# Attention layers: row mask applied in the GpSimd normalisation, value halves summed in PSUM for the 32-wide heads, and reordered vector-engine steps

A Trainium2 kernel in raw Bass, reviewed for correctness before it was run.

## The reference

~~~python
import numpy as np
import jax
import jax.numpy as jnp
def _softmax(x, axis=-1):
    return jax.nn.softmax(x, axis=axis)
def _gelu(x):
    return jax.nn.gelu(x, approximate=True)
def _silu(x):
    return jax.nn.silu(x)
def _sigmoid(x):
    return jax.nn.sigmoid(x)
def _layernorm(x, axis=-1, eps=1e-05):
    m = jnp.mean(x, axis=axis, keepdims=True)
    v = jnp.var(x, axis=axis, keepdims=True)
    return (x - m) / jnp.sqrt(v + eps)
def _scatter_add(tgt, idx, src, axis=0):
    return tgt.at[idx].add(src)
def _segment_sum(src, seg, n):
    return jax.ops.segment_sum(src, seg, n)
kernel_name = 'mk_adj_resnorm_d2_adj_r2_83e2f4'
def setup_inputs(seed: int=0):
    np.random.seed(seed)
    _w = jnp.asarray
    def _rec_inputs():
        import jax
        import jax.numpy as jnp
        _gk = jax.random.key(seed)
        x = -0.0001538 + 1 * jax.random.normal(jax.random.fold_in(_gk, 1), (16, 512, 384), jnp.float32)
        _a = jax.random.bernoulli(jax.random.fold_in(_gk, 2), 0.0078125, (16, 512, 512))
        _a = jnp.logical_or(_a, jnp.swapaxes(_a, -1, -2))
        _a = jnp.logical_or(_a, jnp.eye(512, dtype=bool))
        _af = _a.astype(jnp.float32)
        _af = _af * jax.random.uniform(jax.random.fold_in(_gk, 3), (16, 512, 512), jnp.float32, 0.05, 5.06092)
        adj = _af
        return (x, adj)
    x, adj = _rec_inputs()
    def _L0_gnn_setup():
        import jax, jax.numpy as jnp
        import numpy as np
        D_MODEL = 384
        NHEADS = 8
        D_FF = 1536
        B, N = (8, 512)
        EPS = 1e-06
        def _rmsnorm(x, alpha, gamma):
            x = x * jax.lax.rsqrt(jnp.mean(x * x, axis=-1, keepdims=True) + EPS)
            return alpha * x + gamma
        key = jax.random.key(seed)
        ks = jax.random.split(key, 10)
        d, f = (D_MODEL, D_FF)
        s = 1.0 / np.sqrt(d)
        inp = {'x': jax.random.normal(ks[0], (B, N, d), dtype=jnp.float32), 'attn_bias': jax.random.normal(ks[1], (B, N, N), dtype=jnp.float32), 'wq': jax.random.normal(ks[2], (d, d), dtype=jnp.float32) * s, 'bq': jnp.zeros((d,), jnp.float32), 'wk': jax.random.normal(ks[3], (d, d), dtype=jnp.float32) * s, 'bk': jnp.zeros((d,), jnp.float32), 'wv': jax.random.normal(ks[4], (d, d), dtype=jnp.float32) * s, 'bv': jnp.zeros((d,), jnp.float32), 'wo': jax.random.normal(ks[5], (d, d), dtype=jnp.float32) * s, 'bo': jnp.zeros((d,), jnp.float32), 'w1': jax.random.normal(ks[6], (d, f), dtype=jnp.float32) * s, 'b1': jnp.zeros((f,), jnp.float32), 'w2': jax.random.normal(ks[7], (f, d), dtype=jnp.float32) * (1.0 / np.sqrt(f)), 'b2': jnp.zeros((d,), jnp.float32), 'alpha1': jnp.ones((d,), jnp.float32), 'gamma1': jnp.ones((d,), jnp.float32), 'alpha2': jnp.ones((d,), jnp.float32), 'gamma2': jnp.ones((d,), jnp.float32)}
        return inp
    _L0_gnn_all = _L0_gnn_setup()
    _L0_gnn_in = {k: v for k, v in _L0_gnn_all.items() if k in ('wq', 'bq', 'wk', 'bk', 'wv', 'bv', 'wo', 'bo', 'w1', 'b1', 'w2', 'b2', 'alpha1', 'gamma1', 'alpha2', 'gamma2')}
    del _L0_gnn_all
    def _L1_gnn_setup():
        import jax, jax.numpy as jnp
        import numpy as np
        NUM_HEADS = 12
        HIDDEN = 384
        HEAD = HIDDEN // NUM_HEADS
        B, N = (16, 256)
        key = jax.random.key(seed)
        ks = jax.random.split(key, 9)
        s = 0.02
        return {'x': jax.random.normal(ks[0], (B, N, HIDDEN), jnp.float32), 'spatial_encoding': jax.random.normal(ks[1], (B, N, N), jnp.float32), 'edge_encoding': jax.random.normal(ks[2], (B, N, N), jnp.float32), 'Wq': jax.random.normal(ks[3], (HIDDEN, HIDDEN), jnp.float32) * s, 'Wk': jax.random.normal(ks[4], (HIDDEN, HIDDEN), jnp.float32) * s, 'Wv': jax.random.normal(ks[5], (HIDDEN, HIDDEN), jnp.float32) * s, 'bv': jax.random.normal(ks[6], (HIDDEN,), jnp.float32) * s, 'Wo': jax.random.normal(ks[7], (HIDDEN, HIDDEN), jnp.float32) * s, 'bo': jax.random.normal(ks[8], (HIDDEN,), jnp.float32) * s}
    _L1_gnn_all = _L1_gnn_setup()
    _L1_gnn_in = {k: v for k, v in _L1_gnn_all.items() if k in ('Wq', 'Wk', 'Wv', 'bv', 'Wo', 'bo')}
    del _L1_gnn_all
    return {'x': x, 'adj': adj, 'L0_gnn_wq': _L0_gnn_in['wq'], 'L0_gnn_bq': _L0_gnn_in['bq'], 'L0_gnn_wk': _L0_gnn_in['wk'], 'L0_gnn_bk': _L0_gnn_in['bk'], 'L0_gnn_wv': _L0_gnn_in['wv'], 'L0_gnn_bv': _L0_gnn_in['bv'], 'L0_gnn_wo': _L0_gnn_in['wo'], 'L0_gnn_bo': _L0_gnn_in['bo'], 'L0_gnn_w1': _L0_gnn_in['w1'], 'L0_gnn_b1': _L0_gnn_in['b1'], 'L0_gnn_w2': _L0_gnn_in['w2'], 'L0_gnn_b2': _L0_gnn_in['b2'], 'L0_gnn_alpha1': _L0_gnn_in['alpha1'], 'L0_gnn_gamma1': _L0_gnn_in['gamma1'], 'L0_gnn_alpha2': _L0_gnn_in['alpha2'], 'L0_gnn_gamma2': _L0_gnn_in['gamma2'], 'L1_gnn_Wq': _L1_gnn_in['Wq'], 'L1_gnn_Wk': _L1_gnn_in['Wk'], 'L1_gnn_Wv': _L1_gnn_in['Wv'], 'L1_gnn_bv': _L1_gnn_in['bv'], 'L1_gnn_Wo': _L1_gnn_in['Wo'], 'L1_gnn_bo': _L1_gnn_in['bo']}
def reference(x, adj, L0_gnn_wq, L0_gnn_bq, L0_gnn_wk, L0_gnn_bk, L0_gnn_wv, L0_gnn_bv, L0_gnn_wo, L0_gnn_bo, L0_gnn_w1, L0_gnn_b1, L0_gnn_w2, L0_gnn_b2, L0_gnn_alpha1, L0_gnn_gamma1, L0_gnn_alpha2, L0_gnn_gamma2, L1_gnn_Wq, L1_gnn_Wk, L1_gnn_Wv, L1_gnn_bv, L1_gnn_Wo, L1_gnn_bo):
    import jax
    import jax.numpy as jnp
    def _L0_gnn_ref(x, attn_bias, wq, bq, wk, bk, wv, bv, wo, bo, w1, b1, w2, b2, alpha1, gamma1, alpha2, gamma2):
        import jax, jax.numpy as jnp
        import numpy as np
        D_MODEL = 384
        NHEADS = 8
        D_FF = 1536
        B, N = (8, 512)
        EPS = 1e-06
        def _rmsnorm(x, alpha, gamma):
            x = x * jax.lax.rsqrt(jnp.mean(x * x, axis=-1, keepdims=True) + EPS)
            return alpha * x + gamma
        b, n, d = x.shape
        h = NHEADS
        dh = d // h
        scaling = dh ** (-0.5)
        def split_heads(t):
            return t.reshape(b, n, h, dh).transpose(0, 2, 1, 3)
        q = split_heads(x @ wq + bq)
        k = split_heads(x @ wk + bk)
        v = split_heads(x @ wv + bv)
        scores = jnp.einsum('bhqd,bhkd->bhqk', q, k) * scaling
        scores = scores + attn_bias[:, None, :, :]
        attn = jax.nn.softmax(scores, axis=-1)
        ctx = jnp.einsum('bhij,bhjd->bhid', attn, v)
        ctx = ctx.transpose(0, 2, 1, 3).reshape(b, n, d)
        attn_out = ctx @ wo + bo
        x = _rmsnorm(x + attn_out, alpha1, gamma1)
        ff = jax.nn.silu(x @ w1 + b1) @ w2 + b2
        x = _rmsnorm(x + ff, alpha2, gamma2)
        return x
    def _L1_gnn_ref(x, spatial_encoding, edge_encoding, Wq, Wk, Wv, bv, Wo, bo):
        import jax, jax.numpy as jnp
        import numpy as np
        NUM_HEADS = 12
        HIDDEN = 384
        HEAD = HIDDEN // NUM_HEADS
        B, N = (16, 256)
        b, n, h = x.shape
        scale = jnp.asarray(HIDDEN, x.dtype) ** (-0.5)
        q = (x @ Wq.T).reshape(b, n, NUM_HEADS, HEAD)
        k = (x @ Wk.T).reshape(b, n, NUM_HEADS, HEAD)
        v = (x @ Wv.T + bv).reshape(b, n, NUM_HEADS, HEAD)
        bias = (spatial_encoding + edge_encoding)[:, None]
        scores = jnp.einsum('bqhd,bkhd->bhqk', q, k) * scale + bias
        row_nonzero = jnp.any(scores != 0, axis=-1, keepdims=True)
        scores = jnp.where(row_nonzero, scores, -jnp.inf)
        p = jax.nn.softmax(scores, axis=-1)
        p = jnp.nan_to_num(p)
        out = jnp.einsum('bhqk,bkhd->bqhd', p, v).reshape(b, n, h)
        return out @ Wo.T + bo
    x = _layernorm(x + _L0_gnn_ref(x, adj, L0_gnn_wq, L0_gnn_bq, L0_gnn_wk, L0_gnn_bk, L0_gnn_wv, L0_gnn_bv, L0_gnn_wo, L0_gnn_bo, L0_gnn_w1, L0_gnn_b1, L0_gnn_w2, L0_gnn_b2, L0_gnn_alpha1, L0_gnn_gamma1, L0_gnn_alpha2, L0_gnn_gamma2), axis=-1)
    x = _layernorm(x + _L1_gnn_ref(x, adj, adj, L1_gnn_Wq, L1_gnn_Wk, L1_gnn_Wv, L1_gnn_bv, L1_gnn_Wo, L1_gnn_bo), axis=-1)
    return x
_drawn_inputs = setup_inputs
def setup_inputs(seed=0):
    import zlib
    import numpy as np
    out = dict(_drawn_inputs(seed))
    spreads = {'L0_gnn_bq': (0.0, 0.8),
     'L0_gnn_bk': (0.0, 0.8),
     'L0_gnn_bv': (0.0, 0.1),
     'L0_gnn_bo': (0.0, 0.1),
     'L0_gnn_b1': (0.0, 0.34),
     'L0_gnn_b2': (0.0, 0.1),
     'L0_gnn_alpha1': (1.0, 0.2),
     'L0_gnn_gamma1': (1.0, 0.2),
     'L0_gnn_alpha2': (1.0, 0.2),
     'L0_gnn_gamma2': (1.0, 0.2)}
    factors = {'L1_gnn_Wq': 8.0, 'L1_gnn_Wk': 8.0, 'L1_gnn_bv': 6.312, 'L1_gnn_bo': 2.998}
    for name, (base, spread) in spreads.items():
        noise = np.random.default_rng([zlib.crc32(name.encode()), seed]).standard_normal(out[name].shape)
        drawn = base * np.exp(spread * noise) if base else spread * noise
        out[name] = jnp.asarray(drawn.astype(out[name].dtype))
    for name, factor in factors.items():
        out[name] = (out[name] * factor).astype(out[name].dtype)
    return out
~~~

## The kernel before

This version passed the check below.

Parts that the change does not touch are left out, as marked.

~~~python
from contextlib import ExitStack
import concourse.bass as bass
from concourse import mybir
P = 128
ALU = mybir.AluOpType
ACT = mybir.ActivationFunctionType
AX = mybir.AxisListType
F32 = mybir.dt.float32
F32R = mybir.dt.float32r
RMS_EPS = 1e-6
LN_EPS = 1e-5
class Layer:
    def __init__(self, name, heads, dim, passes, adj_factor, rms, guard):
        self.name, self.H, self.dh, self.passes = name, heads, dim, passes
        self.adj_factor, self.rms, self.guard = adj_factor, rms, guard
        D = heads * dim
        self.rows = 2 * dim if passes == 2 else 4 * dim
        self.lo_at = 64 if dim > 32 else 32
        self.per_tile = 2 if dim > 32 else 4
        self.row_step = P // self.per_tile
        self.NT = heads // self.per_tile
        self.wo_pieces = [(h // self.per_tile, (h % self.per_tile) * self.row_step, dim, h * dim) for h in range(heads)]
        self.tile_dims = P // heads if passes == 2 else dim
        self.tile_heads = P // self.tile_dims
        if passes == 2:
            self.q_to = [(0, 0, 0), (1, 0, dim)]
            self.k_to = [(0, 1, 0), (1, 1, dim), (1, 2, 0), (0, 2, dim)]
        else:
            self.q_to = [(0, 0, 0), (0, 0, dim), (1, 0, 2 * dim), (1, 0, 3 * dim)]
            self.k_to = [(0, 1, 0), (1, 1, dim), (0, 1, 2 * dim), (1, 1, 3 * dim)]
        self.stacks = 1 + len({s for _, s, _ in self.k_to})
def attention_layer(nc, L, x, adj, w, ident_d, out):
    B, N, D = x.shape
    H, dh, NT, M3, QT = L.H, L.dh, L.NT, D // P, N // P
    SCALE = (float(dh) ** -0.5) if L.rms else (float(D) ** -0.5)
    q_scale = SCALE / L.adj_factor
    HALF = QT // 2
    XT, QK, VV, SS = 0, M3, M3 + 2 * M3, M3 + 2 * M3 + QT
    OO = SS + QT * H
    R = OO + QT
    RING = 3
    def prior(n):
        if n >= RING:
            return n - RING
        return max(m for m in range(R) if m % RING == n) - R
    n_copies = [16 * len(to) for to in (L.q_to, L.k_to)]
    PR = 6
    NR = 5
    with ExitStack() as ctx:
        def sb(name, shape, dt=F32):
            return ctx.enter_context(nc.sbuf_tensor(f"{L.name}_{name}", shape, dt))
        def sem(name):
            return ctx.enter_context(nc.semaphore(f"{L.name}_{name}"))
# ... lines 54 to 57 left out
        bv_row, bo_row = sb("bv_row", [P, D]), sb("bo_row", [P, D])
        al_row, ga_row = (sb("al_row", [P, D]), sb("ga_row", [P, D])) if L.rms else (None, None)
        ident = sb("ident", [P, P])
        minus_half = sb("minus_half", [P, QT])
# ... lines 62 to 73 left out
        v_f = sb("v_f", [P, 2, D])
        v_hl = sb("v_hl", [P, QT, H, 2 * L.lo_at], F32R)
        probs = sb("probs", [P, PR, N])
        neg_s = sb("neg_s", [P, NR, N])
        neg_max, row_sum, row_inv, row_keep = (sb(n, [P, 2, QT]) for n in ("neg_max", "row_sum", "row_inv", "row_keep"))
        pt_h, pt_l = sb("pt_h", [P, QT, N], F32R), sb("pt_l", [P, QT, N], F32R)
        ctx_lo = sb("ctx_lo", [dh, N])
        y = sb("y", [P, QT, D])
        stat = sb("stat", [P, QT, 6])
        mean_var = sb("mean_var", [P, QT, 2])
        spread, rstd = sb("spread", [P, QT]), sb("rstd", [P, QT])
        ring = ctx.enter_context(nc.psum_tensor(f"{L.name}_ring", [P, RING, N], F32))
        pt_ps = ctx.enter_context(nc.psum_tensor(f"{L.name}_pt_ps", [P, 2, QT, HALF * P], F32))
        pv_ps = ctx.enter_context(nc.psum_tensor(f"{L.name}_pv_ps", [P, N], F32))
        const_in, consts_set, w_hi, w_lo, bias_set = (sem(n) for n in ("const_in", "consts_set", "w_hi", "w_lo", "bias_set"))
        norm_begun, sum_begun = sem("norm_begun"), sem("sum_begun")
        x_loaded, adj_loaded, x_kept = sem("x_loaded"), sem("adj_loaded"), sem("x_kept")
        bank_full = sem("bank_full")
        xt_hi, xt_lo = sem("xt_hi"), sem("xt_lo")
        qk_hi, qk_lo = sem("qk_hi"), sem("qk_lo")
        q_copied, k_copied = sem("q_copied"), sem("k_copied")
        v_sum, v_hi, v_lo = sem("v_sum"), sem("v_hi"), sem("v_lo")
        k_summed, k_sum_hi, k_sum_split, score_sums, adj_summed, sums_tested = (
            sem(n) for n in ("k_summed", "k_sum_hi", "k_sum_split", "score_sums", "adj_summed", "sums_tested"))
        s_ready, p_exp, inv_made, inv_ready, p_norm = (sem(n) for n in ("s_ready", "p_exp", "inv_made", "inv_ready", "p_norm"))
        pt_full, pt_hi, pt_lo = sem("pt_full"), sem("pt_hi"), sem("pt_lo")
        pv_full, ctx_part, ctx_done = sem("pv_full"), sem("ctx_part"), sem("ctx_done")
        ctx_hi, ctx_lo_done = sem("ctx_hi"), sem("ctx_lo_done")
        y_bias, y_res, y_stat, spread_made, rstd_ready, y_scaled, y_ready, y_stored = (
            sem(n) for n in ("y_bias", "y_res", "y_stat", "spread_made", "rstd_ready", "y_scaled", "y_ready", "y_stored"))
        block = ctx.enter_context(nc.Block())
        def staged(ap, tiles):
            return ap.rearrange("p a b -> p (a b)")[:, 0:tiles * D].rearrange("p (a b) -> p a b", a=tiles)
        raw = {"wq": staged(probs[:, 0:3], M3), "wk": staged(probs[:, 3:6], M3), "wv": staged(y[:], M3),
               "wo": staged(ctx_f[:], NT)}
        by_head = lambda ap: ap.rearrange("p (h d) -> p h d", h=H)
        v_his = [v_hl[:, t, :, 0:dh] for t in range(QT)]
        v_los = [v_hl[:, t, :, L.lo_at:L.lo_at + dh] for t in range(QT)]
        n_const = 3 + len(L.wo_pieces) + 3 + (4 if L.rms else 0) + (1 if L.guard else 0)
        halves = [("wq", wq_h, wq_l), ("wk", wk_h, wk_l), ("wv", wv_h, wv_l), ("wo", wo_h, wo_l)]
        x_t = x.rearrange("b (t p) d -> b p t d", p=P)
        adj_t = adj.rearrange("b (t p) n -> b p t n", p=P)
        out_t = out.rearrange("b (t p) d -> b p t d", p=P)
        @block.sync
        def _(sp):
            sp.wait_ge(consts_set, 1)
            for name in ("wq", "wk", "wv"):
                sp.dma_start(raw[name], w[name].rearrange("(t p) n -> p t n", p=P)).then_inc(const_in, 16)
            for tile, row, n, r0 in L.wo_pieces:
                sp.dma_start(raw["wo"][row:row + n, tile, :], w["wo"][r0:r0 + n, :]).then_inc(const_in, 16)
            sp.dma_start(bv_row[:], w["bv"]).then_inc(const_in, 16)
            sp.dma_start(bo_row[:], w["bo"]).then_inc(const_in, 16)
# ... lines 126 to 135 left out
            sp.wait_ge(w_lo, len(halves))
            def batch(i, first, last):
                for m in range(M3):
                    for which, (to, done) in enumerate(((L.q_to, q_copied), (L.k_to, k_copied))):
# ... lines 140 to 155 left out
                if not last:
                    sp.wait_ge(bank_full, i * R + M3)
                    sp.wait_ge(x_kept, i * 16 + 16)
                    sp.dma_start(x_in[:], x_t[i + 1]).then_inc(x_loaded, 16)
                    sp.wait_ge(s_ready, i * (QT * H) + QT * H)
                    sp.dma_start(adj_sb[:], adj_t[i + 1]).then_inc(adj_loaded, 16)
            batch(0, True, False)
            with sp.Fori(1, B - 1) as i:
                batch(i, False, False)
            batch(B - 1, False, True)
            sp.wait_ge(y_ready, B * QT)
            sp.dma_start(out_t[B - 1], y[:]).then_inc(y_stored, 16)
            sp.wait_ge(y_stored, B * 16)
        @block.gpsimd
        def _(pool):
            pool.memset(ctx_f[:], 0.0).then_inc(consts_set, 1)
            pool.memset(v_hl[:].bitcast(F32), 0.0).then_inc(consts_set, 1)
            pool.memset(minus_half[:], -0.5).then_inc(consts_set, 1)
            if not L.rms:
                pool.memset(bq[:], 0.0).then_inc(consts_set, 1)
                pool.memset(bk[:], 0.0).then_inc(consts_set, 1)
            pool.wait_ge(consts_set, 3 if L.rms else 5)
            def pow_of(i):
                pool.wait_ge(spread_made, i + 1)
                pool.tensor_tensor(out=rstd[:], in0=spread[:], in1=minus_half[:], op=ALU.pow).then_inc(rstd_ready, 1)
            def batch(i, first):
                if not first:
                    pow_of(i - 1)
                for h in range(H):
                    for u in range(2):
                        pool.wait_ge(inv_ready, i * (2 * H) + (2 * h + u + 1))
                        pool.sem_inc(norm_begun, 1)
                        for t in (2 * u, 2 * u + 1):
                            place = probs[:, (QT * h + t) % PR]
                            pool.tensor_scalar(out=place, in0=place,
                                               scalar1=row_inv[:, h % 2, t:t + 1], scalar2=1.0,
                                               op0=ALU.mult, op1=ALU.mult).then_inc(p_norm, 1)
                    if h == H // 2:
                        pool.wait_ge(x_kept, i * 16 + 16)
                        for t in range(QT):
                            pool.tensor_tensor(out=y[:, t], in0=y[:, t], in1=bo_row[:], op=ALU.add).then_inc(y_bias, 1)
            batch(0, True)
            with pool.Fori(1, B) as i:
                batch(i, False)
            pow_of(B - 1)
        def split_by_act(act):
            act.wait_ge(const_in, 16 * n_const)
            for name, hi, lo in halves:
                act.activation(hi[:], raw[name], ACT.Copy, scale=q_scale if name == "wq" else 1.0).then_inc(w_hi, 1)
        @block.scalar
        def _(act):
            split_by_act(act)
            if L.rms:
                act.activation(bq[:], bq[:], ACT.Copy, scale=q_scale).then_inc(bias_set, 1)
                act.wait_ge(bias_set, 1)
            with act.Fori(0, B) as i:
                for d in range(M3):
                    act.wait_ge(bank_full, i * R + (XT + d + 1))
                    act.activation(at_h[:, d], ring[:, (XT + d) % RING], ACT.Copy).then_inc(xt_hi, 1)
                for m in range(M3):
                    for which, (bias, to, done) in enumerate(((bq, L.q_to, q_copied), (bk, L.k_to, k_copied))):
                        n = QK + 2 * m + which
                        act.wait_ge(bank_full, i * R + (n + 1))
# ... lines 219 to 225 left out
                for t in range(QT):
                    act.wait_ge(v_sum, i * QT + (t + 1))
                    act.activation(v_his[t], by_head(v_f[:, t % 2]), ACT.Copy).then_inc(v_hi, 1)
                if L.guard:
                    act.wait_ge(adj_loaded, i * 16 + 16)
# ... lines 231 to 233 left out
                def exp_of(h, t):
                    k = QT * h + t
                    act.wait_ge(s_ready, i * (QT * H) + (k + 1))
                    if k >= PR:
                        act.wait_ge(pt_full, i * (2 * H) + ((k - PR) // 2 + 1))
                    act.activation(probs[:, k % PR], neg_s[:, k % NR], ACT.Exp, scale=-1.0,
                                   bias=neg_max[:, h % 2, t:t + 1],
                                   accum_out=row_sum[:, h % 2, t:t + 1]).then_inc(p_exp, 1)
                def pt_half(h, u):
                    act.wait_ge(pt_full, i * (2 * H) + (2 * h + u + 1))
                    if h:
                        act.wait_ge(pv_full, i * (2 * H) + (2 * h + u - 1))
                    act.activation(pt_h[:, :, u * HALF * P:(u + 1) * HALF * P], pt_ps[:, u], ACT.Copy).then_inc(pt_hi, 1)
                def ctx_tile(c):
                    act.wait_ge(ctx_done, i * H + (c + 1) * L.per_tile)
                    act.activation(at_h[:, c], ctx_f[:, c], ACT.Copy).then_inc(ctx_hi, 1)
                for s in range(H + 2):
                    if s < H:
                        exp_of(s, 0)
                        exp_of(s, 1)
                    if 1 <= s <= H:
                        pt_half(s - 1, 0)
                    if s < H:
                        exp_of(s, 2)
                    if s >= 2:
                        act.wait_ge(pv_full, i * (2 * H) + 2 * (s - 1))
                        act.activation(ctx_lo[:], pv_ps[L.lo_at:L.lo_at + dh], ACT.Copy).then_inc(ctx_part, 1)
                    if 1 <= s <= H:
                        pt_half(s - 1, 1)
                    if s < H:
                        exp_of(s, 3)
                    if s >= 3 and (s - 2) % L.per_tile == 0:
                        ctx_tile((s - 2) // L.per_tile - 1)
                ctx_tile(NT - 1)
                if L.rms:
                    for t in range(QT):
                        act.wait_ge(y_res, i * QT + (QT + t + 1))
                        act.activation(probs[:, t, 0:D], y[:, t], ACT.Square,
                                       accum_out=mean_var[:, t, 1:2]).then_inc(y_stat, 1)
        @block.vector
        def _(dve):
            for k, (name, hi, lo) in enumerate(halves):
                dve.wait_ge(w_hi, k + 1)
                dve.scalar_tensor_tensor(out=lo[:], in0=raw[name], scalar=q_scale if name == "wq" else 1.0,
                                         in1=hi[:], op0=ALU.mult, op1=ALU.subtract).then_inc(w_lo, 1)
            dve.wait_ge(w_lo, 4)
            dve.sem_inc(y_res, QT)
            def finish(i):
                if L.rms:
                    dve.wait_ge(y_stat, i * QT + QT)
                    dve.tensor_scalar(out=spread[:], in0=mean_var[:, :, 1], scalar1=1.0 / D, scalar2=RMS_EPS,
                                      op0=ALU.mult, op1=ALU.add).then_inc(spread_made, 1)
                    dve.wait_ge(rstd_ready, i + 1)
                    for t in range(QT):
                        dve.scalar_tensor_tensor(out=y[:, t], in0=y[:, t], scalar=rstd[:, t:t + 1], in1=al_row[:],
                                                 op0=ALU.mult, op1=ALU.mult).then_inc(y_scaled, 1)
                    for t in range(QT):
                        dve.wait_ge(y_scaled, i * QT + (t + 1))
                        dve.tensor_tensor(out=y[:, t], in0=y[:, t], in1=ga_row[:], op=ALU.add).then_inc(y_ready, 1)
                else:
# ... lines 294 to 304 left out
                    for t in range(QT):
                        dve.tensor_scalar(out=y[:, t], in0=y[:, t], scalar1=mean_var[:, t, 0:1],
                                          scalar2=rstd[:, t:t + 1], op0=ALU.subtract, op1=ALU.mult).then_inc(y_ready, 1)
            def batch(i, first):
                for d in range(M3):
# ... lines 310 to 312 left out
                for m in range(M3):
                    for which, (bias, to, done) in enumerate(((bq, L.q_to, q_copied), (bk, L.k_to, k_copied))):
# ... lines 315 to 323 left out
                        if L.guard and which:
                            dve.wait_ge(k_summed, i * M3 + (m + 1))
                            dve.tensor_scalar(out=k_sum_h[:, m], in0=head_mask[:], scalar1=k_sum[:, m:m + 1],
                                              scalar2=None, op0=ALU.mult).then_inc(k_sum_hi, 1)
                            dve.wait_ge(k_sum_hi, i * M3 + (m + 1))
                            dve.scalar_tensor_tensor(out=k_sum_l[:, m], in0=head_mask[:], scalar=k_sum[:, m:m + 1],
# ... lines 330 to 343 left out
                if L.guard:
                    dve.wait_ge(score_sums, i * M3 + M3)
                    for t in range(QT):
                        dve.wait_ge(adj_summed, i * QT + (t + 1))
                        dve.tensor_scalar(out=sum_nonzero[:, t], in0=pv_ps[:, t * H:(t + 1) * H],
                                          scalar1=adj_sum[:, t:t + 1], scalar2=0.0, op0=ALU.add,
                                          op1=ALU.not_equal).then_inc(sums_tested, 1)
                if not first:
                    finish(i - 1)
                def sum_scores(h, t):
                    k = QT * h + t
                    n = SS + k
                    dve.wait_ge(bank_full, i * R + (n + 1))
                    if k == 0:
                        dve.wait_ge(adj_loaded, i * 16 + 16)
                    if k >= NR:
                        dve.wait_ge(p_exp, i * (QT * H) + (k - NR + 1))
                    dve.sem_inc(sum_begun, 1)
                    dve.tensor_tensor_reduce(out=neg_s[:, k % NR], in0=ring[:, n % RING], in1=adj_sb[:, t],
                                             scale=-L.adj_factor, scalar=3.0e38, op0=ALU.add, op1=ALU.min,
                                             accum_out=neg_max[:, h % 2, t:t + 1]).then_inc(s_ready, 1)
                def inverses(h, u):
                    two = slice(2 * u, 2 * u + 2)
                    dve.wait_ge(p_exp, i * (QT * H) + (QT * h + 2 * u + 2))
                    if L.guard:
                        if h == 0 and u == 0:
                            dve.wait_ge(sums_tested, i * QT + QT)
                        dve.scalar_tensor_tensor(out=row_keep[:, h % 2, two], in0=neg_max[:, h % 2, two], scalar=0.0,
                                                 in1=sum_nonzero[:, two, h], op0=ALU.not_equal,
                                                 op1=ALU.max).then_inc(inv_made, 1)
                        dve.reciprocal(row_inv[:, h % 2, two], row_sum[:, h % 2, two]).then_inc(inv_made, 1)
                        dve.wait_ge(inv_made, i * (4 * H) + 2 * (2 * h + u + 1))
                        dve.tensor_tensor(out=row_inv[:, h % 2, two], in0=row_inv[:, h % 2, two],
                                          in1=row_keep[:, h % 2, two], op=ALU.mult).then_inc(inv_ready, 1)
                    else:
                        dve.reciprocal(row_inv[:, h % 2, two], row_sum[:, h % 2, two]).then_inc(inv_ready, 1)
                def pt_half(h, u):
                    cols = slice(u * HALF * P, (u + 1) * HALF * P)
                    dve.wait_ge(pt_hi, i * (2 * H) + (2 * h + u + 1))
                    dve.tensor_tensor(out=pt_l[:, :, cols], in0=pt_ps[:, u], in1=pt_h[:, :, cols],
                                      op=ALU.subtract).then_inc(pt_lo, 1)
                def ctx_tile(c):
                    dve.wait_ge(ctx_hi, i * NT + (c + 1))
                    dve.tensor_tensor(out=at_l[:, c], in0=ctx_f[:, c], in1=at_h[:, c],
                                      op=ALU.subtract).then_inc(ctx_lo_done, 1)
                for t in range(QT):
                    sum_scores(0, t)
                for s in range(H + 2):
                    if s + 1 < H:
                        sum_scores(s + 1, 0)
                    if 1 <= s <= H:
                        inverses(s - 1, 1)
                    if s + 1 < H:
                        sum_scores(s + 1, 1)
                    if 1 <= s <= H:
                        pt_half(s - 1, 0)
                    if s < H:
                        inverses(s, 0)
                    if s >= 2:
                        g = s - 2
                        row = (g % L.per_tile) * L.row_step
                        dve.wait_ge(ctx_part, i * H + (g + 1))
                        dve.tensor_tensor(out=ctx_f[row:row + dh, g // L.per_tile], in0=pv_ps[0:dh],
                                          in1=ctx_lo[:], op=ALU.add).then_inc(ctx_done, 1)
                    if s + 1 < H:
                        sum_scores(s + 1, 2)
                    if 1 <= s <= H:
                        pt_half(s - 1, 1)
                    if s + 1 < H:
                        sum_scores(s + 1, 3)
                    if s >= 3 and (s - 2) % L.per_tile == 0:
                        ctx_tile((s - 2) // L.per_tile - 1)
                ctx_tile(NT - 1)
                dve.wait_ge(y_bias, i * QT + QT)
                for t in range(QT):
                    n = OO + t
                    dve.wait_ge(bank_full, i * R + (n + 1))
                    dve.tensor_tensor(out=y[:, t], in0=ring[:, n % RING, 0:D], in1=y[:, t],
                                      op=ALU.add).then_inc(y_res, 1)
            batch(0, True)
            with dve.Fori(1, B) as i:
                batch(i, False)
            finish(B - 1)
        @block.tensor
        def _(pe):
            pe.wait_ge(w_lo, 4)
            pe.wait_ge(consts_set, 3 if L.rms else 5)
            with pe.Fori(0, B) as i:
                def claim(n):
# ... lines 433 to 435 left out
                    else:
                        start, done, each = [u for u in ((XT, xt_lo, M3), (QK, qk_lo, 2 * M3), (VV, v_sum, QT),
                                                         (SS, s_ready, QT * H), (OO, y_res, QT)) if u[0] <= m][-1]
                        pe.wait_ge(done, i * each + (m - start + 1 + (QT if done is y_res else 0)))
                    return ring[:, n % RING]
                pe.wait_ge(x_loaded, i * 16 + 16)
                for d in range(M3):
                    bank = claim(XT + d)
                    for t in range(QT):
                        last = pe.transpose(bank[:, t * P:(t + 1) * P], x_in[:, t, d * P:(d + 1) * P], ident[:])
                    last.then_inc(bank_full, 1)
                def sum_of_scores(m):
                    pe.wait_ge(k_sum_split, i * M3 + (m + 1))
                    for t in range(QT):
                        at = t * H + m * L.tile_heads
                        to, toks = pv_ps[:, at:at + L.tile_heads], slice(t * P, (t + 1) * P)
                        for k, (half, sums) in enumerate(((0, k_sum_h), (0, k_sum_l), (1, k_sum_h), (1, k_sum_l))):
                            last = pe.matmul(to, q_half[:, m % q_places, half, toks], sums[:, m],
                                             start=(k == 0), stop=(k == 3))
                    last.then_inc(score_sums, 1)
                for m in range(M3):
                    for which, (w_h_, w_l_) in enumerate(((wq_h, wq_l), (wk_h, wk_l))):
                        n = QK + 2 * m + which
                        bank = claim(n)
                        for d in range(M3):
# ... lines 461 to 465 left out
                            last = pe.matmul(bank, w_l_[:, d, cols], at_h[:, d], start=False, stop=(d == M3 - 1))
                        last.then_inc(bank_full, 1)
                    if L.guard and m:
                        sum_of_scores(m - 1)
                for t in range(QT):
                    bank = claim(VV + t)[:, 0:D]
                    toks = slice(t * P, (t + 1) * P)
                    for d in range(M3):
                        pe.matmul(bank, at_h[:, d, toks], wv_h[:, d], start=(d == 0), stop=False)
                        pe.matmul(bank, at_h[:, d, toks], wv_l[:, d], start=False, stop=False)
                        last = pe.matmul(bank, at_l[:, d, toks], wv_h[:, d], start=False, stop=(d == M3 - 1))
                    last.then_inc(bank_full, 1)
                    if L.guard and t == 0:
                        sum_of_scores(M3 - 1)
                def score(h, t):
                    bank = claim(SS + QT * h + t)
                    for s in range(1, L.stacks):
                        last = pe.matmul(bank, stack[0:L.rows, 0, h, t * P:(t + 1) * P],
                                         stack[0:L.rows, s, h, :], start=(s == 1), stop=(s == L.stacks - 1))
                    last.then_inc(bank_full, 1)
                def weigh(h, u):
                    pe.wait_ge(pt_lo, i * (2 * H) + (2 * h + u + 1))
                    if L.guard and h == 0 and u == 0:
                        pe.wait_ge(sums_tested, i * QT + QT)
                    if h and u == 0:
                        pe.wait_ge(ctx_done, i * H + h)
                    cols = slice(u * HALF * P, (u + 1) * HALF * P)
                    for t in range(QT):
                        lhs = v_hl[:, t, h, :]
                        pe.matmul(pv_ps[0:2 * L.lo_at, cols], lhs, pt_h[:, t, cols], start=(t == 0), stop=False)
                        last = pe.matmul(pv_ps[0:2 * L.lo_at, cols], lhs, pt_l[:, t, cols],
                                         start=False, stop=(t == QT - 1))
                    last.then_inc(pv_full, 1)
                def transposed(h, u):
                    pe.wait_ge(p_norm, i * (QT * H) + (QT * h + 2 * u + 2))
                    if h:
                        pe.wait_ge(pt_lo, i * (2 * H) + (2 * h + u - 1))
                    for c in range(QT):
                        for k in range(HALF):
                            last = pe.transpose(pt_ps[:, u, c, k * P:(k + 1) * P],
                                                probs[:, (QT * h + HALF * u + k) % PR, c * P:(c + 1) * P], ident[:])
                    last.then_inc(pt_full, 1)
                pe.wait_ge(q_copied, i * (M3 * n_copies[0]) + M3 * n_copies[0])
                pe.wait_ge(k_copied, i * (M3 * n_copies[1]) + M3 * n_copies[1])
                for t in range(QT):
                    score(0, t)
                pe.wait_ge(v_lo, i * QT + QT)
                for s in range(H + 2):
                    if s + 1 < H:
                        score(s + 1, 0)
# ... lines 516 to 530 left out
                for t in range(QT):
                    bank = claim(OO + t)[:, 0:D]
                    toks = slice(t * P, (t + 1) * P)
                    for c in range(NT):
                        pe.matmul(bank, at_h[:, c, toks], wo_h[:, c], start=(c == 0), stop=False)
                        pe.matmul(bank, at_h[:, c, toks], wo_l[:, c], start=False, stop=False)
                        last = pe.matmul(bank, at_l[:, c, toks], wo_h[:, c], start=False, stop=(c == NT - 1))
                    last.then_inc(bank_full, 1)
def feed_forward_layer(nc, a, x, w, ident_d, out):
    B, N, D = a.shape
    FT = w["w1"].shape[1] // P
    M3, QT = D // P, N // P
    RING = 4
    LAG = 2
    R = M3 + FT
    with ExitStack() as ctx:
        def sb(name, shape, dt=F32):
            return ctx.enter_context(nc.sbuf_tensor(f"ff_{name}", shape, dt))
        def sem(name):
            return ctx.enter_context(nc.semaphore(f"ff_{name}"))
# ... lines 551 to 563 left out
        ring = ctx.enter_context(nc.psum_tensor("ff_ring", [P, RING, N], F32))
        sums = ctx.enter_context(nc.psum_tensor("ff_sums", [P, QT, N], F32))
# ... lines 566 to 576 left out
        def _(sp):
            sp.dma_start(w1_raw[:], w["w1"].rearrange("(t p) n -> p t n", p=P)).then_inc(const_in, 16)
            sp.dma_start(w2_raw[:], w["w2"].rearrange("(t p) n -> p t n", p=P)).then_inc(const_in, 16)
            for to, what in ((b1, "b1"), (b2_row, "b2"), (al_row, "alpha"), (ga_row, "gamma")):
                sp.dma_start(to[:], w[what]).then_inc(const_in, 16)
            sp.dma_start(ident[:], ident_d).then_inc(const_in, 16)
            sp.dma_start(a_in[:], a_t[0]).then_inc(a_loaded, 16)
            def batch(i, last):
                sp.wait_ge(a_loaded, i * 16 + 16)
                sp.wait_ge(y_res, i * QT + QT)
# ... lines 587 to 599 left out
        @block.gpsimd
        def _(pool):
            pool.memset(minus_half[:], -0.5).then_inc(consts_set, 1)
            pool.wait_ge(consts_set, 1)
            pool.wait_ge(const_in, 16 * 7)
            with pool.Fori(0, B) as i:
                pool.wait_ge(x_loaded, i * 16 + 16)
                for t in range(QT):
                    pool.tensor_tensor(out=x_res[:, t], in0=x_res[:, t], in1=ga_row[:], op=ALU.add).then_inc(x_gamma, 1)
                for k in range(2):
                    pool.wait_ge(spread_made, i * 2 + (k + 1))
                    pool.tensor_tensor(out=rstd[:, k], in0=spread[:, k], in1=minus_half[:],
                                       op=ALU.pow).then_inc(rstd_ready, 1)
        @block.scalar
        def _(act):
            act.wait_ge(const_in, 16 * 7)
            act.activation(w1_h[:], w1_raw[:], ACT.Copy).then_inc(w_hi, 1)
            act.activation(w2_h[:], w2_raw[:], ACT.Copy, scale=0.5).then_inc(w_hi, 1)
            act.activation(b1_half[:], b1[:], ACT.Copy, scale=0.5).then_inc(w_hi, 1)
            act.wait_ge(w_hi, 3)
            with act.Fori(0, B) as i:
                for d in range(M3):
                    act.wait_ge(bank_full, i * R + (d + 1))
                    act.activation(at_h[:, d], ring[:, d % RING], ACT.Copy).then_inc(xt_hi, 1)
                for f in range(FT + 1):
                    if f < FT:
# ... lines 626 to 630 left out
                    if f:
                        g = f - 1
                        act.wait_ge(h_mul, i * FT + (g + 1))
                        if g >= 3:
                            act.wait_ge(down_done, i * (FT - 1) + (g - 2))
                        act.activation(hid_h[:, g % 3], act_f[:, g % 2], ACT.Copy).then_inc(h_hi, 1)
                for t in range(QT):
                    act.wait_ge(y_res, i * QT + (QT + t + 1))
                    act.activation(junk[:, t], y[:, t], ACT.Square, accum_out=squares[:, t:t + 1]).then_inc(y_square, 1)
        @block.vector
        def _(dve):
# ... lines 642 to 644 left out
            dve.scalar_tensor_tensor(out=w2_l[:], in0=w2_raw[:], scalar=0.5, in1=w2_h[:],
                                     op0=ALU.mult, op1=ALU.subtract).then_inc(w_lo, 1)
            dve.sem_inc(y_sum, QT)
            dve.sem_inc(y_res, QT)
            dve.sem_inc(y_mixed, QT)
            dve.sem_inc(y_stored, 16)
            with dve.Fori(0, B) as i:
# ... lines 652 to 655 left out
                for f in range(FT + 1):
                    if f < FT:
# ... lines 658 to 660 left out
                        dve.scalar_tensor_tensor(out=act_f[:, f % 2], in0=tanh[:, f % 2], scalar=1.0, in1=lin[:, f % 2],
                                                 op0=ALU.add, op1=ALU.mult).then_inc(h_mul, 1)
                    if f:
                        g = f - 1
# ... lines 665 to 676 left out
                dve.tensor_scalar(out=spread[:, 0], in0=squares[:], scalar1=1.0 / D, scalar2=RMS_EPS,
                                  op0=ALU.mult, op1=ALU.add).then_inc(spread_made, 1)
                dve.wait_ge(rstd_ready, i * 2 + 1)
                for t in range(QT):
                    dve.scalar_tensor_tensor(out=y[:, t], in0=y[:, t], scalar=rstd[:, 0, t:t + 1], in1=al_row[:],
                                             op0=ALU.mult, op1=ALU.mult).then_inc(y_scaled, 1)
                dve.wait_ge(x_gamma, i * QT + QT)
                for t in range(QT):
# ... lines 685 to 697 left out
                for t in range(QT):
                    dve.tensor_scalar(out=y[:, t], in0=y[:, t], scalar1=mean_var[:, t, 0:1],
                                      scalar2=rstd[:, 1, t:t + 1], op0=ALU.subtract, op1=ALU.mult).then_inc(y_ready, 1)
        @block.tensor
        def _(pe):
            pe.wait_ge(w_lo, 2)
            pe.wait_ge(const_in, 16 * 7)
            with pe.Fori(0, B) as i:
                pe.wait_ge(a_loaded, i * 16 + 16)
                for d in range(M3):
                    for t in range(QT):
                        last = pe.transpose(ring[:, d, t * P:(t + 1) * P], a_in[:, t, d * P:(d + 1) * P], ident[:])
                    last.then_inc(bank_full, 1)
                def up(f):
                    n = M3 + f
# ... lines 713 to 717 left out
                    for d in range(M3):
# ... lines 719 to 722 left out
                        last = pe.matmul(bank, w1_l[:, d, cols], at_h[:, d], start=False, stop=(d == M3 - 1))
                    last.then_inc(bank_full, 1)
                def down(f):
                    pe.wait_ge(h_lo, i * FT + (f + 1))
                    for t in range(QT):
# ... lines 728 to 734 left out
                        if f == FT - 1:
                            last.then_inc(sums_full, 1)
                    if f < FT - 1:
                        last.then_inc(down_done, 1)
                for f in range(FT + LAG):
                    if f < FT:
# ... lines 741 to 743 left out
def build(nc, a, out, B, N, D):
    x1 = nc.dram_tensor("attended_dram", (B, N, D), F32, kind="Internal").ap()
    x2 = nc.dram_tensor("layer_0_dram", (B, N, D), F32, kind="Internal").ap()
# ... lines 747 to 757 left out
COLUMNS = ("L0_gnn_bq", "L0_gnn_bk", "L0_gnn_b1")
BY_DIMENSION = ("L0_gnn_wq", "L0_gnn_bq", "L0_gnn_wk", "L0_gnn_bk")
BY_DIMENSION_1 = ("L1_gnn_Wq", "L1_gnn_Wk")
ROWS = ("L0_gnn_bv", "L0_gnn_bo", "L0_gnn_b2", "L0_gnn_alpha1", "L0_gnn_gamma1", "L0_gnn_alpha2",
        "L0_gnn_gamma2", "L1_gnn_bv", "L1_gnn_bo")
TRANSPOSED = ("L1_gnn_Wq", "L1_gnn_Wk", "L1_gnn_Wv", "L1_gnn_Wo")
def kernel(**inputs):
# ... lines 765 to 769 left out
    inputs = dict(inputs, ident=_np.eye(P, dtype=_np.float32),
                  head_mask=_np.tile(_np.eye(4, dtype=_np.float32), (32, 1)))
    arrays, args = {}, {}
    for name, v in inputs.items():
# ... lines 774 to 786 left out
        args[name] = nc.dram_tensor(f"in_{name}_dram", v.shape, _mybir.dt.from_np(v.dtype), kind="ExternalInput").ap()
    B, N, D = inputs["x"].shape
    out = nc.dram_tensor("out_0_dram", (B, N, D), _mybir.dt.float32, kind="ExternalOutput").ap()
# ... lines 790 to 793 left out
~~~

## The change

The change takes work off the vector engine in the attention loop. For the guarded layer the keep mask is no longer multiplied into `row_inv`; GpSimd applies it as the second scalar of its normalising `tensor_scalar`, under a new semaphore `keep_ready`. For the layer with 32-wide heads, the high and low halves of V are accumulated in the same PSUM rows by three matmuls, so ScalarE copies the finished context straight into `ctx_f` and the vector add disappears. The second pair of inverses of a head also moves ahead of the next score sum, so that normalisation can start earlier.

~~~diff
--- before.py
+++ after.py
@@ -18,8 +18,9 @@
         self.lo_at = 64 if dim > 32 else 32
         self.per_tile = 2 if dim > 32 else 4
         self.row_step = P // self.per_tile
         self.NT = heads // self.per_tile
+        self.v_halves_added = passes == 2
         self.wo_pieces = [(h // self.per_tile, (h % self.per_tile) * self.row_step, dim, h * dim) for h in range(heads)]
         self.tile_dims = P // heads if passes == 2 else dim
         self.tile_heads = P // self.tile_dims
         if passes == 2:
@@ -28,8 +29,11 @@
         else:
             self.q_to = [(0, 0, 0), (0, 0, dim), (1, 0, 2 * dim), (1, 0, 3 * dim)]
             self.k_to = [(0, 1, 0), (1, 1, dim), (0, 1, 2 * dim), (1, 1, 3 * dim)]
         self.stacks = 1 + len({s for _, s, _ in self.k_to})
+    def ctx_rows(self, head):
+        row = (head % self.per_tile) * self.row_step
+        return row, row + self.dh
 def attention_layer(nc, L, x, adj, w, ident_d, out):
     B, N, D = x.shape
     H, dh, NT, M3, QT = L.H, L.dh, L.NT, D // P, N // P
     SCALE = (float(dh) ** -0.5) if L.rms else (float(D) ** -0.5)
@@ -94,9 +98,9 @@
         q_copied, k_copied = sem("q_copied"), sem("k_copied")
         v_sum, v_hi, v_lo = sem("v_sum"), sem("v_hi"), sem("v_lo")
         k_summed, k_sum_hi, k_sum_split, score_sums, adj_summed, sums_tested = (
             sem(n) for n in ("k_summed", "k_sum_hi", "k_sum_split", "score_sums", "adj_summed", "sums_tested"))
-        s_ready, p_exp, inv_made, inv_ready, p_norm = (sem(n) for n in ("s_ready", "p_exp", "inv_made", "inv_ready", "p_norm"))
+        s_ready, p_exp, keep_ready, inv_ready, p_norm = (sem(n) for n in ("s_ready", "p_exp", "keep_ready", "inv_ready", "p_norm"))
         pt_full, pt_hi, pt_lo = sem("pt_full"), sem("pt_hi"), sem("pt_lo")
         pv_full, ctx_part, ctx_done = sem("pv_full"), sem("ctx_part"), sem("ctx_done")
         ctx_hi, ctx_lo_done = sem("ctx_hi"), sem("ctx_lo_done")
         y_bias, y_res, y_stat, spread_made, rstd_ready, y_scaled, y_ready, y_stored = (
@@ -183,13 +187,16 @@
                     pow_of(i - 1)
                 for h in range(H):
                     for u in range(2):
                         pool.wait_ge(inv_ready, i * (2 * H) + (2 * h + u + 1))
+                        if L.guard:
+                            pool.wait_ge(keep_ready, i * (2 * H) + (2 * h + u + 1))
                         pool.sem_inc(norm_begun, 1)
                         for t in (2 * u, 2 * u + 1):
                             place = probs[:, (QT * h + t) % PR]
                             pool.tensor_scalar(out=place, in0=place,
-                                               scalar1=row_inv[:, h % 2, t:t + 1], scalar2=1.0,
+                                               scalar1=row_inv[:, h % 2, t:t + 1],
+                                               scalar2=row_keep[:, h % 2, t:t + 1] if L.guard else 1.0,
                                                op0=ALU.mult, op1=ALU.mult).then_inc(p_norm, 1)
                     if h == H // 2:
                         pool.wait_ge(x_kept, i * 16 + 16)
                         for t in range(QT):
@@ -256,9 +263,13 @@
                     if s < H:
                         exp_of(s, 2)
                     if s >= 2:
                         act.wait_ge(pv_full, i * (2 * H) + 2 * (s - 1))
-                        act.activation(ctx_lo[:], pv_ps[L.lo_at:L.lo_at + dh], ACT.Copy).then_inc(ctx_part, 1)
+                        if L.v_halves_added:
+                            act.activation(ctx_lo[:], pv_ps[L.lo_at:L.lo_at + dh], ACT.Copy).then_inc(ctx_part, 1)
+                        else:
+                            act.activation(ctx_f[slice(*L.ctx_rows(s - 2)), (s - 2) // L.per_tile], pv_ps[0:dh],
+                                           ACT.Copy).then_inc(ctx_done, 1)
                     if 1 <= s <= H:
                         pt_half(s - 1, 1)
                     if s < H:
                         exp_of(s, 3)
@@ -369,15 +380,10 @@
                         if h == 0 and u == 0:
                             dve.wait_ge(sums_tested, i * QT + QT)
                         dve.scalar_tensor_tensor(out=row_keep[:, h % 2, two], in0=neg_max[:, h % 2, two], scalar=0.0,
                                                  in1=sum_nonzero[:, two, h], op0=ALU.not_equal,
-                                                 op1=ALU.max).then_inc(inv_made, 1)
-                        dve.reciprocal(row_inv[:, h % 2, two], row_sum[:, h % 2, two]).then_inc(inv_made, 1)
-                        dve.wait_ge(inv_made, i * (4 * H) + 2 * (2 * h + u + 1))
-                        dve.tensor_tensor(out=row_inv[:, h % 2, two], in0=row_inv[:, h % 2, two],
-                                          in1=row_keep[:, h % 2, two], op=ALU.mult).then_inc(inv_ready, 1)
-                    else:
-                        dve.reciprocal(row_inv[:, h % 2, two], row_sum[:, h % 2, two]).then_inc(inv_ready, 1)
+                                                 op1=ALU.max).then_inc(keep_ready, 1)
+                    dve.reciprocal(row_inv[:, h % 2, two], row_sum[:, h % 2, two]).then_inc(inv_ready, 1)
                 def pt_half(h, u):
                     cols = slice(u * HALF * P, (u + 1) * HALF * P)
                     dve.wait_ge(pt_hi, i * (2 * H) + (2 * h + u + 1))
                     dve.tensor_tensor(out=pt_l[:, :, cols], in0=pt_ps[:, u], in1=pt_h[:, :, cols],
@@ -388,23 +394,22 @@
                                       op=ALU.subtract).then_inc(ctx_lo_done, 1)
                 for t in range(QT):
                     sum_scores(0, t)
                 for s in range(H + 2):
+                    if 1 <= s <= H:
+                        inverses(s - 1, 1)
                     if s + 1 < H:
                         sum_scores(s + 1, 0)
-                    if 1 <= s <= H:
-                        inverses(s - 1, 1)
                     if s + 1 < H:
                         sum_scores(s + 1, 1)
                     if 1 <= s <= H:
                         pt_half(s - 1, 0)
                     if s < H:
                         inverses(s, 0)
-                    if s >= 2:
+                    if s >= 2 and L.v_halves_added:
                         g = s - 2
-                        row = (g % L.per_tile) * L.row_step
                         dve.wait_ge(ctx_part, i * H + (g + 1))
-                        dve.tensor_tensor(out=ctx_f[row:row + dh, g // L.per_tile], in0=pv_ps[0:dh],
+                        dve.tensor_tensor(out=ctx_f[slice(*L.ctx_rows(g)), g // L.per_tile], in0=pv_ps[0:dh],
                                           in1=ctx_lo[:], op=ALU.add).then_inc(ctx_done, 1)
                     if s + 1 < H:
                         sum_scores(s + 1, 2)
                     if 1 <= s <= H:
@@ -490,12 +495,16 @@
                     if h and u == 0:
                         pe.wait_ge(ctx_done, i * H + h)
                     cols = slice(u * HALF * P, (u + 1) * HALF * P)
                     for t in range(QT):
-                        lhs = v_hl[:, t, h, :]
-                        pe.matmul(pv_ps[0:2 * L.lo_at, cols], lhs, pt_h[:, t, cols], start=(t == 0), stop=False)
-                        last = pe.matmul(pv_ps[0:2 * L.lo_at, cols], lhs, pt_l[:, t, cols],
-                                         start=False, stop=(t == QT - 1))
+                        if L.v_halves_added:
+                            to, hi = pv_ps[0:2 * L.lo_at, cols], v_hl[:, t, h, :]
+                        else:
+                            to, hi = pv_ps[0:dh, cols], v_hl[:, t, h, 0:dh]
+                        pe.matmul(to, hi, pt_h[:, t, cols], start=(t == 0), stop=False)
+                        if not L.v_halves_added:
+                            pe.matmul(to, v_hl[:, t, h, dh:2 * dh], pt_h[:, t, cols], start=False, stop=False)
+                        last = pe.matmul(to, hi, pt_l[:, t, cols], start=False, stop=(t == QT - 1))
                     last.then_inc(pv_full, 1)
                 def transposed(h, u):
                     pe.wait_ge(p_norm, i * (QT * H) + (QT * h + 2 * u + 2))
                     if h:
~~~

## The check

The check is the build for the chip, then a run in the instruction-level simulator with its race detector on. The run must end, and the outputs must be finite and agree with the reference within bounds. The ways it can end:

A. it passes
B. a data race: two accesses to the same memory (SBUF, PSUM or DRAM) that nothing orders, a PSUM bank conflict among them
C. a semaphore race: a wait that different increments can meet, or an increment or clear that is not ordered with a wait and can change what the wait sees
D. deadlock or hang: instructions wait on each other for ever, whether the build finds the cycle, the simulator stops, or the run times out
E. NaN or inf turns up in an output or on the way
F. wrong values: finite, but they differ from the reference by more than the check allows
G. a read of memory that was never written or still holds another tile's data, or an access out of bounds
H. the build refuses the kernel: no space, an operand or instruction that the hardware rules do not allow, or a check of the builder such as low-precision accumulation
I. the chip stops the program with an error

## The review, before the run

Layer 0 has 8 heads of 48 and must use `passes == 2`, because four 48-row pieces exceed 128. Layer 1 has 12 heads of 32 and takes the new `else` branches.

**`row_keep` and `row_inv` (DVE writes, Pool reads).**
- RAW: Pool waits for `inv_ready` and `keep_ready` at `i * (2 * H) + (2 * h + u + 1)`. DVE calls `inverses` in the order (0,0), (0,1), (1,0), ..., (H-1,1). Each call adds one to each semaphore in the guarded layer, 24 per batch, so the counts match.
- WAR: `inverses(h+2, u)` waits for `p_exp` up to k = 4h+9+2u. That exp waited for `pt_full` >= 2h+u+2. `transposed(h,u)` is increment 2h+u+1 and waited for `p_norm` 4h+2u+2, so Pool has finished reading both scalars.
- Across batches, the output projection closes the chain.

**Reordering in DVE.** `inverses(s-1, 1)` waits for `p_exp` >= 4s. `sum_scores(s+1, 0)` has k = 4s+4 and waits for `p_exp` >= k-4 = 4s, the same value. The swap adds no wait before any instruction that ACT or PE needs, so no cycle arises in either layer.

**`ctx_done` (layer 1).** ACT is now the only incrementer, with H per batch.
- `weigh(h,0)` waits for h. ACT copies head h-1 at its step h+1, where `ctx_part` used to be signalled, so `ctx_done` comes no later than before.
- `ctx_tile(c)` on ACT waits for `(c + 1) * L.per_tile`. At s = 6 that is 4, and heads 0 to 3 were copied at s = 2 to 5. This wait also covers the same-engine RAW on `ctx_f`.
- DVE reads `ctx_f` only after `ctx_hi`.

**`ctx_f` reuse.** It first stages `wo`. ACT's first context write follows PE's `pe.wait_ge(w_lo, 4)`, so both readers of the staged weights are done. Later batches follow the previous output projection, which consumes `at_l` made from `ctx_f`.

**`pv_ps`.**
- ACT reads after both halves (`pv_full` >= 2(s-1)), and PE overwrites after `ctx_done`, so no bank conflict appears.
- The guard sums are read before `weigh(0,0)` through `sums_tested`.
- The next batch's sums follow the last copy through `ctx_hi` and `ctx_lo_done`.
- The allocation still totals 3 + 4 + 1 = 8 banks.

**Accumulation.** For each column half, `start=(t == 0)` falls on the first matmul only, and the added V-low matmul has `start=False`. The second half's start clears written-bits in the bank, but the first half is already complete. Rows 32:64 are neither written by `weigh` nor read by ACT's context copy in this layer.

**Layouts.** `v_hl[:, t, h, dh:2 * dh]` is 32:64, which equals `lo_at:lo_at+dh` only because dh = 32. That holds here. ACT output starts at partitions 0, 32, 64 or 96 with 32 rows, which is legal. Both Pool pointer scalars are F32.

**Numerics.** The low-times-low term is dropped in layer 1, as the projections already do. Multiplying by inverse and then by keep gives the same masked result. `row_sum` of an all-zero row is positive, so its inverse is finite.

**Least trusted place.** Removing `dve.wait_ge(inv_made, ...)` also removes an explicit completion point for the read of `neg_max` by the `row_keep` instruction. `sum_scores(h+2, 0)` later overwrites column 0 of that slot.
- Its `p_exp` wait covers ACT's read. Its bank claim reaches back only to `s_ready` 4h+6, issued before `inverses(h,0)`.
- What remains is a write after a read on one in-order engine, with several long DVE instructions between (two score sums, a half subtraction, another `inverses`). The later write cannot overtake that read.
- The RAW on `neg_max` is covered by `p_exp`. A detector demanding a semaphore for same-engine WAR would object.

Chances: A 0.77, B 0.12, C 0.02, D 0.02, E 0.01, F 0.02, G 0.01, H 0.02, I 0.01.

Forecast: A.

## The result

The version failed with a data race.

~~~text
RaceCondition: Single-core race (core 0)
WRITE(a1_neg_max) without proper synchronization with prior op READ(a1_neg_max) which is DVE instruction #3173, but this WRITE is only synchronized with DVE instructions through #3172.
Prior Instruction I-4297 : DVE TensorScalarPtr wait:S[a1_sums_tested]>=4 out=[dt.float32@a1_row_keep_set:[[8, 128], [1, 2]]] in=[dt.float32@a1_neg_max_set:[[8, 128], [1, 2]], 0, dt.float32@a1_sum_nonzero_set:[[48, 128], [12, 2]]] op0=AluOpType.not_equal reverse0=False op1=AluOpType.max reverse1=False apply_transpose=False is_tensor_scalar_addr=False is_scalar_tensor_tensor=True is_tensor_tensor_scan=False negate_second_output=False  update:S[a1_keep_ready]++1
Current Instruction I-4313 : DVE TENSOR_TENSOR_REDUCE_ADD_MIN out=[dt.float32@a1_neg_s_set+1536:[[2560, 128], [1, 512]], dt.float32@a1_neg_max_set:[[8, 128], [1, 1]]] in=[dt.float32@a1_ring_set:[[1536, 128], [1, 512]], dt.float32@a1_adj_set:[[2048, 128], [1, 512]], 300000000000000000000000000000000000000, -2] isa_opcode=174 verify=True op_name=TENSOR_TENSOR_REDUCE_ADD_MIN rd1_en=True subdim=0 shape=CustomDveShape.TTSS imm2=0.0 row=1 perf_max=0 stateful=False 
~~~

## The repair

A later version passed the same check. Against the failing version:

~~~diff
--- before.py
+++ after.py
@@ -363,18 +363,20 @@
                     finish(i - 1)
                 def sum_scores(h, t):
                     k = QT * h + t
                     n = SS + k
                     dve.wait_ge(bank_full, i * R + (n + 1))
                     if k == 0:
                         dve.wait_ge(adj_loaded, i * 16 + 16)
                     if k >= NR:
                         dve.wait_ge(p_exp, i * (QT * H) + (k - NR + 1))
+                    if L.guard and h >= 2:
+                        dve.wait_ge(keep_ready, i * (2 * H) + (2 * (h - 2) + t // 2 + 1))
                     dve.sem_inc(sum_begun, 1)
                     dve.tensor_tensor_reduce(out=neg_s[:, k % NR], in0=ring[:, n % RING], in1=adj_sb[:, t],
                                              scale=-L.adj_factor, scalar=3.0e38, op0=ALU.add, op1=ALU.min,
                                              accum_out=neg_max[:, h % 2, t:t + 1]).then_inc(s_ready, 1)
                 def inverses(h, u):
                     two = slice(2 * u, 2 * u + 2)
                     dve.wait_ge(p_exp, i * (QT * H) + (QT * h + 2 * u + 2))
                     if L.guard:
                         if h == 0 and u == 0:
~~~

## Why

**The two accesses.** The read is the `row_keep` instruction in `inverses`, with `in0=neg_max[:, h % 2, two]`. Its printed wait, `S[a1_sums_tested]>=4`, is issued only for `h == 0 and u == 0`, and 4 is `i * QT + QT` in the batch with i = 0. It reads columns 0 and 1 of slot 0.

The write is the `accum_out` of `sum_scores`. The message shows column 0 of slot 0, `neg_s` at +1536 = 3 × 512, and ring bank 0. That fits `sum_scores(2, 0)`: k = 8, `k % NR` = 3. With M3 = 3 and QT = 4, SS = 13, so n = 21 and `n % RING` = 0.

**Code order on DVE.** At s = 0 come `sum_scores(1, 0)`, `sum_scores(1, 1)`, `inverses(0, 0)` with the read, `sum_scores(1, 2)` and `sum_scores(1, 3)`. At s = 1 come `inverses(0, 1)` and then `sum_scores(2, 0)` with the write.

**What the write has waited for.**
- `bank_full` for n = 21. PE's claim reaches back to `prior(21)` = 18, which is `s_ready` >= 18 - 13 + 1 = 6. The sixth score sum is `sum_scores(1, 1)`, directly before the read in code.
- `p_exp` >= 8 - 5 + 1 = 4. Exp number 3 itself waited only for `s_ready` >= 4. The wait in `inverses(0, 1)` has the same value.

So DVE's completions are known up to `sum_scores(1, 1)` and no further. This matches the tool's "DVE instruction #3173" against "only synchronized with DVE instructions through #3172".

**What the change removed.** In the version before, `dve.wait_ge(inv_made, i * (4 * H) + 2 * (2 * h + u + 1))` stood between the mask instruction and the multiply. It was there for the multiply's inputs, but it also made DVE wait for the read of `neg_max` to complete. The change deleted the multiply and that wait together. The read now increments `keep_ready`, for which only Pool waits.

**The repair.** Its one addition, under `if L.guard and h >= 2:`, is `dve.wait_ge(keep_ready, i * (2 * H) + (2 * (h - 2) + t // 2 + 1))`.
- For h = 2, t = 0, i = 0 the value is 1, the increment of the flagged read. `t // 2` picks the half u whose columns contain t.
- Only the mask instruction increments `keep_ready`, 2 × H times per batch, so no other increment can meet the wait.
- The awaited instruction stands earlier in DVE's own code, so the wait cannot hang.
- `h >= 2` suffices inside a batch because the slot is `h % 2`. For heads 0 and 1 of the next batch, the chain through `ctx_hi`, `ctx_done`, `pv_full` and `p_norm` already includes Pool's `keep_ready` waits.
- Only the guarded layer reads `neg_max` on DVE. ACT's reads are covered by `p_exp`.

This is a cure. The write is ordered after the completed read, and the detector is not bypassed. The repair contains nothing else.

The direct V accumulation and its ScalarE copy play no part. The moved `inverses(s - 1, 1)` adds no newer completion before this write, so putting it back would not help; that was not run.

**Not settled.** The tool reports one pair. By the visible waits the same gap recurs for later heads at u = 0. For u = 1 it depends on PE's step order, which is partly left out. The tool does not name #3172; the match with `sum_scores(1, 1)` is inferred from the code order.

## On a chip

Harm is unlikely: five DVE instructions stand between the read and the write (a reciprocal, two 512-column score sums, and the two of `inverses(0, 1)`). The Trainium skill, "VectorE: DVE Perf Modes", measures stale same-engine reads after writes with no semaphore, and says that one intervening DVE op removes them. It measures no write after a read between two instructions, so safety here is inferred and not shown.

## The review in hindsight

The review found the exact place and the cause. It named the removed `dve.wait_ge(inv_made, ...)`, the read of `neg_max`, `sum_scores(h+2, 0)`, and a bank claim that reaches back only to `s_ready` 4h+6. For h = 0 that is the 6 worked out for the failing pair under Why. It then forecast A, with 0.12 on B.

The step that went wrong is "What remains is a write after a read on one in-order engine" and "The later write cannot overtake that read." It took the engine's program order as an ordering the check accepts, although its next line allowed that a detector might not.

Case B is two accesses that nothing orders, and the review had shown that no wait orders them. The old code also pointed that way: DVE waits on semaphores that its own instructions increment, as in `dve.wait_ge(inv_made, ...)`, `dve.wait_ge(y_scaled, ...)` and `dve.wait_ge(k_sum_hi, ...)`. Those order reads after writes, so they suggest the rule for the reverse case without proving it.

A small slip: the "half subtraction" it places between the two does not occur for h = 0, because `pt_half` starts at s = 1.

## What to carry to other kernels

When a change deletes a wait, list every earlier access whose completion that wait established, not only the hazard it was written for; here it also covered a write after a read. For each reuse of a slot, follow the semaphores back to the last completed instruction of every reader, those on the writing engine included. In this check, in-order issue on one engine did not count as ordering a later write after an earlier read. If the reader already increments a semaphore, check whether the overwrite waits for that reader's own count, and whether any other increment could meet that wait.
